# A change to a kernel

A Trainium2 kernel in Tile. Each change is traced through the code before it is run; then its result is given, and at the end why.

## The inputs

The reference program's inputs, by name, type and shape:

~~~text
x: float32 [1, 48, 48, 768]
L0_conv_qkv_w: float32 [768, 2304]
L0_conv_qkv_b: float32 [2304]
L0_conv_proj_w: float32 [768, 768]
L0_conv_proj_b: float32 [768]
L0_conv_rel_pos_h: float32 [95, 64]
L0_conv_rel_pos_w: float32 [95, 64]
L0_conv_ln1_g: float32 [768]
L0_conv_ln1_b: float32 [768]
L0_conv_ln2_g: float32 [768]
L0_conv_ln2_b: float32 [768]
L0_conv_mlp_w1: float32 [768, 3072]
L0_conv_mlp_b1: float32 [3072]
L0_conv_mlp_w2: float32 [3072, 768]
L0_conv_mlp_b2: float32 [768]
L1_conv_w1: float32 [2, 8, 96, 96]
L1_conv_b1: float32 [2, 8, 96]
L1_conv_w2: float32 [2, 8, 96, 96]
L1_conv_b2: float32 [2, 8, 96]
~~~

## The kernel

This version passes the check below. Parts that the changes do not touch are left out, as marked.

~~~python
from contextlib import ExitStack
from functools import partial
import concourse.bass as bass
import concourse.tile as tile
from concourse import mybir
from concourse.bass import ds, ts
from concourse._compat import with_exitstack
F32 = mybir.dt.float32
F32R = mybir.dt.float32r
I32 = mybir.dt.int32
AF = mybir.ActivationFunctionType
ALU = mybir.AluOpType
AX = mybir.AxisListType
PSUM = bass.MemoryType.PSUM
DRAM = bass.MemoryType.DRAM
P = 128
HW = 48
T = HW * HW
NT = T // P
C = 768
NC = C // P
HD = 64
SG = 768
FF = 4 * C
FCH = 256
TB = 768
G = 384
NB = 8
BS = C // NB
CH = C // 2
KW = HW // 2 + 1
LAM = 0.01
LOW = -3.0e38
BIG = 1.0e15
V_LN1G, V_LN1B, V_LN2G, V_LN2B, V_QB, V_KB, V_VB, V_B1 = 0, 6, 12, 18, 24, 30, 36, 42
V_N = V_B1 + FF // P
# ... lines 37 to 62 left out
):
    nc = tc.nc
    def balanced_copy(i, dst, src):
        if i % 2:
            nc.scalar.copy(dst, src)
        else:
            nc.vector.tensor_copy(dst, src)
    const = ctx.enter_context(tc.tile_pool(name="const", bufs=1))
    ident = const.tile([P, P], F32, name="ident")
    nc.sync.dma_start(out=ident, in_=c_ident)
    vec = const.tile([P, V_N], F32, name="vec")
    nc.sync.dma_start(out=vec, in_=vecs)
    eps = const.tile([P, 1], F32, name="eps")
    nc.vector.memset(eps, 1e-5)
    ones = const.tile([P, P], F32, name="ones")
    nc.vector.memset(ones, 1.0)
    def col(i):
        return vec[:, i : i + 1]
    dram = ctx.enter_context(tc.tile_pool(name="scratch", bufs=1, space=DRAM))
    z1 = [dram.tile([HW * 2 * KW, CH], F32, name=f"z1_{k}") for k in range(2)]
    z2 = [dram.tile([HW * 2 * KW, CH], F32, name=f"z2_{k}") for k in range(2)]
    q_d = [dram.tile([P, T], F32, name=f"q_d{i}") for i in range(NC)]
    k_d = [dram.tile([P, T], F32, name=f"k_d{i}") for i in range(NC)]
    v_d = dram.tile([T, C], F32, name="v_d")
    oT = dram.tile([C, T], F32, name="oT")
    big1 = ctx.enter_context(tc.tile_pool(name="big1", bufs=1))
    main = big1.tile([P, NT * C], F32, name="main")
    x1 = main.rearrange("p (t c) -> p t c", t=NT)
    shared = big1.tile([P, NC * TB + 9 * G], F32, name="shared")
    xt = shared[:, : NC * TB].rearrange("p (c t) -> p c t", c=NC)
    xs = shared[:, NC * TB :].rearrange("p (k c t) -> p k c t", k=3, c=3)
    def normalise(pool, src, hat=None, made=None):
        stats = pool.tile([P, 2, 6], F32, name="stats")
        for i in range(2):
            nc.vector.bn_stats(stats[:, i, :], src[:, ts(i, C // 2)])
        mv = pool.tile([P, 2], F32, name="mv")
        nc.vector.bn_aggr(mv, stats.rearrange("p a b -> p (a b)"))
        rstd = pool.tile([P, 1], F32, name="rstd")
        nc.scalar.activation(rstd, mv[:, 1:2], AF.Sqrt, bias=eps)
        nc.vector.reciprocal(rstd, rstd)
        if hat is None:
            hat = pool.tile([P, C], F32, name="hat", bufs=4)
        last = nc.vector.tensor_scalar(hat, src, mv[:, 0:1], rstd, ALU.subtract, ALU.mult)
        if made is not None:
            made.append(last)
        return hat
    def transposed(psum, hats, dst, g, gcol, bcol, tag):
        for c in range(NC):
            tp = psum.tile([P, G], F32, name="tp", tag=tag)
            for i, hat in enumerate(hats):
                nc.tensor.transpose(tp[:, ts(i, P)], hat[:, ts(c, P)], ident)
            if c % 2:
                nc.scalar.activation(
                    dst[:, c, ts(g, G)], tp, AF.Identity, bias=col(bcol + c), scale=col(gcol + c)
                )
            else:
                nc.vector.tensor_scalar(
                    dst[:, c, ts(g, G)], tp, col(gcol + c), col(bcol + c), ALU.mult, ALU.add
                )
    def left(eng, a11, a12, a21, a22, s):
        eng.tensor_tensor(s[0], a21, a22, ALU.add)
        eng.tensor_tensor(s[1], s[0], a11, ALU.subtract)
        eng.tensor_tensor(s[2], a12, s[1], ALU.subtract)
        eng.tensor_tensor(a21, a11, a21, ALU.subtract)
    def right(eng, b11, b12, b21, b22, t):
        eng.tensor_tensor(t[0], b12, b11, ALU.subtract)
        eng.tensor_tensor(t[1], b22, t[0], ALU.subtract)
        eng.tensor_tensor(t[2], b21, t[1], ALU.subtract)
        eng.tensor_tensor(b12, b22, b12, ALU.subtract)
    def sums_of_tokens(xt, xs, piece=None):
        b11, b12, b21, b22 = (xt[:, ds(3 * i, 3), ts(j, G)] for i in range(2) for j in range(2))
        t1, t2, t4 = (xs[:, i] for i in range(3))
        steps = ((t1, b12, b11), (t2, b22, t1), (t4, b21, t2), (b12, b22, b12))
        for i, (dst, a, b) in enumerate(steps):
            if piece is None or piece == min(i, 2):
                nc.vector.tensor_tensor(dst, a, b, ALU.subtract)
    def parts_of_tokens(xt, xs, at=slice(None)):
        blocks = [xt[:, ds(3 * i, 3), ts(j, G)] for i, j in ((0, 0), (1, 0), (0, 1), (1, 1))]
        return [a[:, :, at] for a in (*blocks, *(xs[:, i] for i in range(3)))]
    blocks = x.rearrange("(a h b w) c -> a b h w c", h=8, b=3, w=16)
    def by_rows(a):
        return a.rearrange("p (h b w) -> p b h w", h=8, b=3, w=16)
    def by_blocks(a):
        return a.rearrange("p (b h w) -> p b h w", h=8, b=3, w=16)
    with ExitStack() as flag_scope:
        flag_pool = flag_scope.enter_context(tc.tile_pool(name="flag", bufs=1))
        sums = flag_pool.tile([P, NC * (T // G)], F32, name="sums")
        inverse = flag_pool.tile([P, G], F32, name="inverse")
        nc.vector.memset(inverse, 0.0)
        col_parts = flag_pool.tile([P, 2 * T], F32, name="col_parts")
        col_hi, col_lo = (col_parts[:, ts(i, T)].bitcast(F32R) for i in range(2))
        pw = col_parts.rearrange("p (c f) -> p c f", c=NC)
        with ExitStack() as att:
            cst = att.enter_context(tc.tile_pool(name="att_const", bufs=1))
            relT = cst.tile([P, 2, 2, 112], F32, name="relT")
            select = cst.tile([P, 2, P], F32R, name="select")
            r_pool = att.enter_context(tc.tile_pool(name="att_r", bufs=2))
            b_pool = att.enter_context(tc.tile_pool(name="att_b", bufs=3))
            banks = []
            def small_banks(psum, n):
                banks[:] = [psum.tile([P, G], F32, name=f"small{i}") for i in range(n)]
                for bank in banks:
                    nc.vector.memset(bank, 0.0)
            def small_bank():
                banks.append(banks.pop(0))
                return banks[-1]
            copies = [0]
            def two_parts(hi, lo, src):
                both = shared[:, ds(3 * T + (copies[0] % 2) * G, G)]
                copies[0] += 1
                dims = {f"x{i}": k for i, k in enumerate(src.shape[1:])}
                names = " ".join(dims)
                both = both.rearrange(f"p ({names}) -> p {names}", **dims)
                nc.scalar.copy(both, src)
                nc.scalar.copy(hi, src)
                nc.vector.tensor_tensor(lo, both, hi.bitcast(F32), ALU.subtract)
            heads = {}
            def fetch_values(pr):
                nc.sync.dma_start(
                    out=heads[pr][2], in_=v_d[:, ts(pr, P)].rearrange("(k p) f -> p k f", p=P)
                )
            def fetch(pr, pool=None):
                if pool is None:
                    three = [shared[:, ts(i, T)] for i in range(3)]
                else:
                    three = [pool.tile([P, T], F32, name=name) for name in ("qT", "kT", "v")]
                qT, kT, v = three
                nc.sync.dma_start(out=qT, in_=q_d[pr])
                nc.sync.dma_start(out=kT, in_=k_d[pr])
                heads[pr] = qT, kT, v.rearrange("p (k f) -> p k f", k=NT)
            def columns(pr, i):
                qT = heads[pr][0].rearrange("p (c b h w) -> p b w c h", c=6, b=3, h=8)
                ps = small_bank().rearrange("p (w c h) -> p w c h", w=8, h=8)
                for r in range(8):
                    w = 8 * i + r
                    for j in range(2):
                        nc.tensor.matmul(
                            ps[ds(64 * j, HW), r], relT[:, j, 1, 47 - w : 95 - w],
                            qT[:, w // 16, w % 16], start=True, stop=True,
                        )
                hi, lo = (
# ... lines 204 to 210 left out
            def relative(pr, c):
# ... lines 212 to 221 left out
                row_hi = r_pool.tile([P, G], F32R, name="row_hi")
                row_lo = r_pool.tile([P, G], F32R, name="row_lo")
                two_parts(row_hi, row_lo, hp)
                terms = b_pool.tile([P, 3, 3, G], F32R, name="terms")
# ... lines 226 to 239 left out
            def constants():
                nc.vector.memset(relT, 0.0)
                for j in range(2):
                    nc.sync.dma_start(out=relT[ts(j, 64), j], in_=rel)
                nc.vector.tensor_scalar(relT, relT, HD**0.5, None, ALU.mult)
                raw = shared[:, ds(3 * T + 2 * G, 2 * P)].rearrange("p (a k) -> p a k", a=2)
                for j in range(2):
                    nc.sync.dma_start(out=raw[ts(j, 64)], in_=c_select)
                nc.vector.tensor_copy(select, raw)
            def queries_keys_values(qkv):
                size = 0
                def view(*shape):
                    nonlocal size
                    n = 1
                    for k in shape:
                        n *= k
                    size += n
                    a = main[:, ds(size - n, n)]
                    if len(shape) == 2:
                        return a.rearrange("p (a b) -> p a b", b=shape[1])
                    return a.rearrange("p (a b c) -> p a b c", b=shape[1], c=shape[2])
                xt, xs = view(NC, TB), view(3, 3, G)
                pairs = [(view(NC, 2, P), view(3, 3, P)) for _ in range(2)]
                wpool = qkv.enter_context(tc.tile_pool(name="qkv_w", bufs=1))
                stage = qkv.enter_context(tc.tile_pool(name="qkv_out", bufs=7))
                upool = qkv.enter_context(tc.tile_pool(name="qkv_u", bufs=2))
                ln1 = qkv.enter_context(tc.tile_pool(name="ln1", bufs=3))
                psum = qkv.enter_context(tc.tile_pool(name="ps_qkv", bufs=1, space=PSUM))
                small_banks(qkv.enter_context(tc.tile_pool(name="ps_q", bufs=1, space=PSUM)), 2)
                wv = wpool.tile([P, NC, C], F32, name="wv")
                wvs = wpool.tile([P, 3, 3, CH], F32, name="wvs")
                def weights_of_values(k):
                    nc.sync.dma_start(
                        out=wv[:, :, ts(k, CH)],
                        in_=qkv_w[:, ds(2 * C + k * CH, CH)].rearrange("(c p) f -> p c f", p=P),
                    )
                    if k == 0:
                        return
                    left(
                        nc.gpsimd, wv[:, 0:3, :CH], wv[:, 3:6, :CH], wv[:, 0:3, CH:], wv[:, 3:6, CH:],
                        [wvs[:, i] for i in range(3)],
                    )
                def weights_of(pr, slot, behind=None):
                    w, ws = pairs[slot]
                    for i in range(2):
# ... lines 285 to 288 left out
                        if behind is not None:
                            tc.add_manual_dep(
# ... lines 291 to 302 left out
                def arrive(g):
                    x3 = b_pool.tile([P, 3, C], F32, name="x3", tag="terms")
                    for i in range(3):
                        nc.sync.dma_start(out=x3[:, i], in_=blocks[g, i])
                    arrived[g] = x3
                normalised = []
                def normal(t):
                    x3 = arrived[t // 3]
                    normalise(ln1, x3[:, t % 3], x3[:, t % 3], normalised)
                def channels_first(g):
                    x3 = arrived[g]
                    for c0 in range(0, NC, 2):
                        tp = [psum.tile([P, G], F32, name=f"m{c0 % 4 + j}") for j in range(2)]
# ... lines 316 to 328 left out
                def seven(product):
                    bank = [psum.tile([P, G], F32, name=f"m{i}") for i in range(4)]
                    def made(i, k, first):
                        product(bank[i], k, first)
                        return bank[i]
                    m1 = upool.tile([P, G], F32, name="m1")
                    nc.scalar.copy(m1, made(0, 1, True))
                    u = upool.tile([P, G], F32, name="u")
                    nc.vector.tensor_tensor(u, made(1, 6, True), m1, ALU.add)
                    u7 = upool.tile([P, G], F32, name="u7")
# ... lines 339 to 343 left out
                def queries_and_keys(p, pr, w, ws):
# ... lines 345 to 351 left out
                    def product(bank, k, first):
                        a, b = pairs_of[k]
                        for c in range(3):
                            nc.tensor.matmul(
                                bank, a[:, c, :], b[:, c, :], start=(first and c == 0),
                                stop=(c == 2), skip_group_check=not first,
                            )
                    for i, j, bank, other in seven(product):
                        bias = col((V_QB, V_KB)[i - 1] + pr)
                        o = stage.tile([P, G], F32, name="o")
# ... lines 362 to 368 left out
                def values(p, i):
# ... lines 370 to 378 left out
                    def product(bank, k, first):
                        a, b = pairs_of[k]
                        for c in range(3):
                            nc.tensor.matmul(
                                bank, a[:, c, :], b[:, c, :], start=(first and c == 0),
                                stop=(c == 2), skip_group_check=not first,
                            )
                    for k, j, bank, other in seven(product):
                        o = stage.tile([P, G], F32, name="o")
# ... lines 388 to 437 left out
            with tc.manual_schedule(engines={mybir.EngineType.PE, mybir.EngineType.SP}):
                with ExitStack() as qkv:
                    queries_keys_values(qkv)
                psum = att.enter_context(tc.tile_pool(name="ps_att", bufs=1, space=PSUM))
                small_banks(psum, 1)
                kv_b = att.enter_context(tc.tile_pool(name="att_kv_b", bufs=1))
                o_pool = att.enter_context(tc.tile_pool(name="att_o", bufs=2))
                kv = [None, kv_b]
                exps = main.rearrange("p (n j q) -> p n j q", n=18, j=2)
                RUN = 9
                def scores(pr, c, kt, p):
                    qT, kT = heads[pr][:2]
                    a, b = divmod(kt, 3)
                    sp = psum.tile([P, 2, 512], F32, name="sp", bufs=3)
# ... lines 452 to 464 left out
                def products(op, v, kt0, ps, first):
                    for i in range(first, first + 3):
                        for j in range(2):
                            nc.tensor.matmul(
                                op[ts(j, 64)], v[:, kt0 + i, ts(j, 64)], ps[i][:, j, :],
                                start=(kt0 + i == 0), stop=(kt0 + i == NT - 1),
                            )
                def set_aside(op):
                    ot = o_pool.tile([P, G], F32, name="ot")
                    nc.scalar.copy(ot, op)
                    return ot
                def finish(pr, c, acc, ot):
# ... lines 477 to 482 left out
                    rden = o_pool.tile([P, G], F32, name="rden", bufs=1)
# ... lines 484 to 490 left out
                    o = o_pool.tile([P, G], F32, name="o")
# ... lines 492 to 496 left out
                for n, (pr, c, u) in enumerate(runs):
# ... lines 498 to 503 left out
                    if u == 0:
                        acc = o_pool.tile([P, 2, G], F32, name="acc")
# ... lines 506 to 535 left out
                    if u == 0:
                        op = psum.tile([P, G], F32, name="op")
# ... lines 538 to 543 left out
        ln2 = flag_scope.enter_context(tc.tile_pool(name="ln2", bufs=4))
        for i in range(4):
            ln2.tile([P, C], F32, name="hat")
        pj = flag_scope.enter_context(tc.tile_pool(name="proj", bufs=6))
        def residual(t):
            nc.sync.dma_start(out=x1[:, t, :], in_=x[ts(t, P), :])
            nc.gpsimd.tensor_tensor(x1[:, t, :], x1[:, t, :], pb, ALU.add)
        def outputs(t, og=None):
            if og is None:
                og = pj.tile([P, NC, P], F32, name="og")
            nc.sync.dma_start(out=og, in_=oT[:, ts(t, P)].rearrange("(c p) t -> p c t", p=P))
            return og
        def projected(psum, t, og):
            for k in range(2):
                pp = psum.tile([P, CH], F32, name="pp", tag="o")
                for c in range(NC):
                    nc.tensor.matmul(
                        pp, og[:, c, :], pw[:, c, ts(k, CH)], start=(c == 0), stop=(c == NC - 1)
                    )
                half = x1[:, t, ts(k, CH)]
                nc.vector.tensor_tensor(half, pp, half, ALU.add)
        EARLY = NT // 2
        with tc.tile_pool(name="ps_flag", bufs=1, space=PSUM) as psum, tc.tile_pool(
            name="ps_early", bufs=2, space=PSUM
        ) as psum_early, tc.manual_schedule(engines={mybir.EngineType.PE}):
            early = {t: outputs(t) for t in range(3)}
            pb = pj.tile([P, C], F32, name="pb", bufs=1)
            nc.sync.dma_start(out=pb, in_=proj_b[0, :].partition_broadcast(P))
            b2 = pj.tile([P, C], F32, name="b2_early", bufs=1)
# ... lines 573 to 575 left out
            total = flag_pool.tile([P, 2], F32, name="total")
            nc.vector.tensor_reduce(total[:, 0:1], sums, AX.X, ALU.add)
            nc.vector.tensor_reduce(total[:, 1:2], inverse, AX.X, ALU.add)
            within = flag_pool.tile([P, 2], F32, name="within")
            nc.vector.tensor_scalar(within, total, BIG, None, ALU.is_lt)
            both = flag_pool.tile([P, 1], F32, name="both")
            nc.vector.tensor_tensor(both, within[:, 0:1], within[:, 1:2], ALU.mult)
            for t in range(1, EARLY):
                if t == 2:
                    line = psum.tile([1, P], F32, name="line")
                    nc.tensor.transpose(line, both, ident)
                    all_f = flag_pool.tile([1, 1], F32, name="all_f")
                    nc.vector.tensor_reduce(all_f, line, AX.X, ALU.min)
                    all_i = flag_pool.tile([1, 1], I32, name="all_i")
# ... lines 590 to 596 left out
        with tc.If(safe < 1):
            with ExitStack() as att:
                xnT = main.rearrange("p (c t) -> p c t", c=NC)
                with tc.tile_pool(name="g_ln1", bufs=3) as ln1, tc.tile_pool(
                    name="g_ps_ln1", bufs=2, space=PSUM
                ) as psum:
                    for g in range(T // G):
                        hats = []
                        for i in range(3):
                            xi = ln1.tile([P, C], F32, name="g_xt")
# ... lines 607 to 609 left out
                psum = att.enter_context(tc.tile_pool(name="ps_gen", bufs=2, space=PSUM))
                cst = att.enter_context(tc.tile_pool(name="gen_const", bufs=1))
                w_pool = att.enter_context(tc.tile_pool(name="gen_w", bufs=1))
                q_pool = att.enter_context(tc.tile_pool(name="gen_q", bufs=1))
                p_pool = att.enter_context(tc.tile_pool(name="gen_p", bufs=2))
                s_pool = att.enter_context(tc.tile_pool(name="gen_s", bufs=2))
                relT = cst.tile([HD, 2, 112], F32, name="g_relT")
                nc.sync.dma_start(out=relT, in_=rel)
                kb = cst.tile([P, NC], F32, name="g_kb")
# ... lines 619 to 622 left out
                for pr in range(NC):
                    w3 = []
                    for n, name in enumerate(("g_wq", "g_wk", "g_wv")):
                        w = w_pool.tile([P, NC, P], F32, name=name)
# ... lines 627 to 632 left out
                    vb = w_pool.tile([P, P], F32, name="g_vb")
                    nc.sync.dma_start(out=vb, in_=v_b[0, ts(pr, P)].partition_broadcast(P))
                    for g in range(T // G):
                        kp = psum.tile([P, G], F32, name="g_kp", tag="m")
# ... lines 637 to 649 left out
                    for g in range(T // G):
                        vp = psum.tile([P, 3, P], F32, name="g_vp", tag="m")
# ... lines 652 to 660 left out
                    for sg in range(T // SG):
                        q_aug = [
                            q_pool.tile([112, SG], F32, name=f"q_aug{j}", tag=f"q_aug{j}", bufs=2)
                            for j in range(2)
                        ]
                        for i in range(2):
                            qp = psum.tile([P, G], F32, name="qp", tag="m")
# ... lines 668 to 672 left out
                            nc.scalar.activation(
                                q_aug[0][0:64, ts(i, G)], qp[0:64, :], AF.Identity,
                                bias=vec[0:64, V_QB + pr : V_QB + pr + 1],
                            )
                            nc.vector.tensor_scalar(
                                q_aug[1][0:64, ts(i, G)], qp[64:128, :],
                                vec[64:128, V_QB + pr : V_QB + pr + 1], None, ALU.add,
                            )
                        for i in range(2):
                            hp = psum.tile([P, G], F32, name="g_hp", tag="m")
                            for r in range(8):
                                h = sg * 16 + i * 8 + r
                                for j in range(2):
                                    nc.tensor.matmul(
                                        hp[ts(j, 64), ts(r, HW)],
                                        relT[:, 0, 47 - h : 111 - h],
                                        q_aug[j][0:64, ds((i * 8 + r) * HW, HW)],
                                        start=True, stop=True,
                                    )
                            nc.scalar.copy(q_aug[0][64:112, ts(i, G)], hp[0:48, :])
                            nc.vector.tensor_copy(q_aug[1][64:112, ts(i, G)], hp[64:112, :])
                        rwT = q_pool.tile([P, SG], F32, name="rwT")
                        q_by_w = [q.rearrange("p (h w) -> p w h", w=HW) for q in q_aug]
                        rwT_by_w = rwT.rearrange("p (h w) -> p w h", w=HW)
                        for i in range(2):
                            wp = psum.tile([P, 24, 16], F32, name="g_wp", tag="m")
                            for r in range(24):
                                w = i * 24 + r
                                for j in range(2):
                                    nc.tensor.matmul(
                                        wp[ts(j, 64), r, :],
                                        relT[:, 1, 47 - w : 111 - w],
                                        q_by_w[j][0:64, w, :],
                                        start=True, stop=True,
                                    )
                            balanced_copy(i, rwT_by_w[:, ts(i, 24), :], wp)
                        rw = q_pool.tile([P, SG // P, P], F32, name="rw")
                        for i in range(2):
                            rp = psum.tile([P, 3, P], F32, name="g_rp", tag="m")
                            for k in range(3):
                                nc.tensor.transpose(rp[:, k, :], rwT[:, ts(3 * i + k, P)], ident)
                            balanced_copy(i, rw[:, ts(i, 3), :], rp)
                        for j in range(2):
                            for qt in range(SG // P):
                                s = p_pool.tile([P, T], F32, name="s")
                                mx = s_pool.tile([P, T // G], F32, name="mx")
# ... lines 719 to 721 left out
                                for g in range(T // G):
                                    sp = psum.tile([P, G], F32, name="g_sp", tag="s")
                                    nc.tensor.matmul(
                                        sp, q_aug[j][:, ts(qt, P)], k_aug[j][:, ts(g, G)],
                                        start=True, stop=True,
                                    )
                                    nc.vector.tensor_tensor_reduce(
                                        s[:, ts(g, G)].rearrange("p (a b) -> p a b", b=HW),
                                        sp.rearrange("p (a b) -> p a b", b=HW),
                                        by_col, 1.0, LOW, ALU.add, ALU.max, mx[:, g : g + 1],
                                    )
                                nmx = s_pool.tile([P, 1], F32, name="nmx")
                                nc.vector.tensor_reduce(nmx, mx, AX.X, ALU.max, negate=True)
                                den = s_pool.tile([P, 1], F32, name="g_den")
                                nc.scalar.activation(s, s, AF.Exp, bias=nmx, accum_out=den)
                                rden = s_pool.tile([P, 1], F32, name="rden")
                                nc.vector.reciprocal(rden, den)
                                diag = s_pool.tile([P, P], F32, name="diag")
                                nc.gpsimd.tensor_scalar(diag, ident, rden, None, ALU.mult)
                                op = psum.tile([P, P], F32, name="g_op", tag="o")
                                for kg in range(NT // 3):
                                    tp = psum.tile([P, 3, P], F32, name="tpp", tag="t")
                                    for i in range(3):
                                        nc.tensor.transpose(tp[:, i, :], s[:, ts(3 * kg + i, P)], ident)
                                    pT = s_pool.tile([P, 3, P], F32, name="pT", bufs=4)
                                    balanced_copy(kg, pT, tp)
                                    for i in range(3):
                                        kt = 3 * kg + i
# ... lines 750 to 753 left out
                                bp = psum.tile([P, P], F32, name="bp", tag="m")
                                nc.tensor.matmul(bp, ones, diag, start=True, stop=True)
                                rows = slice(64 * j, 64 * j + 64)
                                bc = s_pool.tile([P, P], F32, name="bc")
                                nc.scalar.copy(bc[rows, :], bp[rows, :])
                                ot = s_pool.tile([P, P], F32, name="ot_g")
                                nc.vector.tensor_tensor(ot[rows, :], op[rows, :], bc[rows, :], ALU.mult)
                                nc.sync.dma_start(
                                    out=oT[ds(pr * P + 64 * j, 64), ds(sg * SG + qt * P, P)],
                                    in_=ot[rows, :],
                                )
            with tc.tile_pool(name="g_ps_proj", bufs=2, space=PSUM) as psum:
# ... lines 766 to 771 left out
        with tc.tile_pool(name="ps_proj", bufs=2, space=PSUM) as psum:
            hats = []
            for t in range(EARLY, NT):
                projected(psum, t, later[t] if t in later else outputs(t))
                n = t - EARLY
                if n < 6:
                    hats.append(normalise(ln2, x1[:, n, :]))
                    nc.gpsimd.tensor_tensor(x1[:, n, :], x1[:, n, :], b2, ALU.add)
                if n in (2, 5):
                    transposed(psum, hats, xt, n // 3, V_LN2G, V_LN2B, tag="t")
                    hats = []
                if n == 5:
                    sums_of_tokens(xt, xs)
    turn = ctx.enter_context(tc.tile_pool(name="turn", bufs=6))
    first_loads = []
    def load_frequencies(half, k0):
        rows = z1[half].rearrange("(r k) c -> r k c", k=KW)
        tiles = []
        for k in range(k0, min(k0 + 4, KW), 2):
            n = min(2, KW - k)
            zi = turn.tile([P, C], F32, name="zi", tag="turn")
            zi = zi[: 2 * HW].rearrange("p (k c) -> p k c", c=CH)
            nc.sync.dma_start(out=zi[:, :n], in_=rows[:, k : k + n, :])
            tiles.append(zi)
        return tiles
    with ExitStack() as mlp:
        bias = mlp.enter_context(tc.tile_pool(name="mlp_const", bufs=1))
        b2 = bias.tile([P, C], F32, name="b2")
        nc.sync.dma_start(out=b2, in_=mlp_b2[0, :].partition_broadcast(P))
        rows_dft = bias.tile([P, 6, 2 * 2 * KW], F32, name="rows_dft")
        nc.sync.dma_start(out=rows_dft, in_=c_rows)
        psum = mlp.enter_context(tc.tile_pool(name="ps_mlp", bufs=1, space=PSUM))
        hpool = mlp.enter_context(tc.tile_pool(name="mlp_h", bufs=2))
        upool = mlp.enter_context(tc.tile_pool(name="mlp_u", bufs=2))
        wpool = mlp.enter_context(tc.tile_pool(name="mlp_w", bufs=2))
        n_f = FF // FCH
        kept = {}
        def hidden(p, n):
            w = wpool.tile([P, NC, FCH], F32, name="w1")
# ... lines 811 to 813 left out
            ws = wpool.tile([P, 3, 3, P], F32, name="w1s")
            a11, a12, a21, a22 = (w[:, ds(3 * j, 3), ts(i, P)] for i in range(2) for j in range(2))
            left(nc.gpsimd, a11, a12, a21, a22, [ws[:, i] for i in range(3)])
            v = wpool.tile([P, 2, C], F32, name="w2")
# ... lines 818 to 820 left out
            vs = wpool.tile([P, 3, CH], F32, name="w2s")
            right(
                nc.gpsimd, v[:, 0, :CH], v[:, 0, CH:], v[:, 1, :CH], v[:, 1, CH:],
                [vs[:, i] for i in range(3)],
            )
            h = hpool.tile([P, 2, TB], F32, name="hT")
            hs = hpool.tile([P, 3, G], F32, name="hs", bufs=1)
            kept[p, n] = h, hs, v, vs
            bank = [psum.tile([P, G], F32, name=f"h{i}") for i in range(4)]
            def product(i, a, b, start):
                for c in range(3):
                    nc.tensor.matmul(
                        bank[i], a[:, c, :], b[:, c, :],
                        start=(start and c == 0), stop=(c == 2), skip_group_check=not start,
                    )
            def gelu(i, k, src):
                nc.scalar.activation(
                    h[:, i, ts(k, G)], src, AF.Gelu, bias=col(V_B1 + 2 * n + i)
                )
            def summed(src, other, name, bufs=2):
                t = upool.tile([P, G], F32, name=name, bufs=bufs)
                nc.vector.tensor_tensor(t, src, other, ALU.add)
                return t
            b11, b21, t3, b22, t1, t2, t4 = parts_of_tokens(xt, xs)
            s1, s2, s4 = (ws[:, i] for i in range(3))
            product(0, a11, b11, True)
            m1 = upool.tile([P, G], F32, name="m1")
            nc.scalar.copy(m1, bank[0])
            product(1, s2, t2, True)
            u = summed(bank[1], m1, "u")
            yield
            product(2, a21, t3, True)
            u7 = summed(bank[2], u, "u7")
            product(3, s1, t1, True)
            gelu(1, 1, summed(bank[3], u7, "c", 3))
            yield
# ... lines 857 to 868 left out
        def added(p, n, i):
            h, hs, v, vs = kept[p, n]
            bank = [psum.tile([P, CH], F32, name=f"o{k}") for k in range(4)]
            if n == 0:
                acc[i] = upool.tile([P, CH], F32, name=f"acc{i}", bufs=1)
# ... lines 874 to 876 left out
            s1, s2, s4 = (hs[:, k, ts(i, P)] for k in range(3))
            b11, t3, b21, b22 = (v[:, f, ts(k, CH)] for f in range(2) for k in range(2))
            t1, t2, t4 = (vs[:, k] for k in range(3))
            t = 2 * (p * 3) + i
            x11, x12, x21, x22 = (
                x1[:, t + 3 * j, ts(k, CH)] for j in range(2) for k in range(2)
            )
            def product(k, a, b, start, *into):
                nc.tensor.matmul(bank[k], a, b, start=start, stop=True, skip_group_check=not start)
                for dst in into:
                    nc.vector.tensor_tensor(dst, bank[k], dst, ALU.add)
            nc.tensor.matmul(bank[0], a11, b11, start=True, stop=True)
            if n == 0:
                nc.vector.tensor_copy(acc[i], bank[0])
            else:
                nc.vector.tensor_tensor(acc[i], bank[0], acc[i], ALU.add)
            product(1, s2, t2, True, acc[i])
            product(2, s3, t3, True, x22)
            product(3, s1, t1, True, x22)
            product(0, a12, b21, False, x11)
            product(2, a22, t4, False, x21)
            product(3, s4, b22, False, x12)
            if n == n_f - 1:
                nc.vector.tensor_tensor(x21, x21, acc[i], ALU.add)
                nc.gpsimd.tensor_tensor(x12, x12, acc[i], ALU.add)
                nc.gpsimd.tensor_tensor(x22, x22, acc[i], ALU.add)
        def rows_forward(p):
            for k in range(2):
                for g in (2 * p, 2 * p + 1):
                    for a, parts in enumerate(((0,), (1, 2), (3, 4), (5,))):
                        zp = psum.tile([2 * 2 * KW, CH], F32, name="zp", tag=f"o{a}")
                        for b in parts:
                            nc.tensor.matmul(
                                zp, rows_dft[:, b, :], x1[:, 3 * g + b // 2, ts(k, CH)],
                                start=(b == parts[0]), stop=(b == parts[-1]),
                            )
                        zt = turn.tile([2 * 2 * KW, CH], F32, name="zt", bufs=8)
                        if p < 2:
                            nc.scalar.copy(zt, zp)
                        else:
                            balanced_copy(a, zt, zp)
                        nc.sync.dma_start(out=z1[k][ts(4 * g + a, 4 * KW), :], in_=zt)
                if (p, k) == (2, 0):
                    first_loads.extend(load_frequencies(0, k0) for k0 in (0, 4))
        hats = {}
        def normalised(p, i):
            t = 6 * p + i
            hats[i] = turn.tile([P, C], F32, name="hat2", tag="turn")
            normalise(upool, x1[:, t, :], hats[i])
            nc.gpsimd.tensor_tensor(x1[:, t, :], x1[:, t, :], b2, ALU.add)
        def turned(piece):
            for i in range(4 * piece, 4 * piece + 4):
                j, c = divmod(i, NC)
                tp = psum.tile([P, G], F32, name="tp2", tag=f"h{i % 4}")
                for k in range(3):
                    nc.tensor.transpose(tp[:, ts(k, P)], hats[3 * j + k][:, ts(c, P)], ident)
                nc.scalar.activation(
                    xt[:, c, ts(j, G)], tp, AF.Identity, bias=col(V_LN2B + c), scale=col(V_LN2G + c)
                )
        with tc.manual_schedule(engines={mybir.EngineType.PE}):
# ... lines 937 to 952 left out
    with ExitStack() as sp:
        psum = sp.enter_context(tc.tile_pool(name="ps_spec", bufs=2, space=PSUM))
        cst = sp.enter_context(tc.tile_pool(name="spec_const", bufs=1))
        zin = sp.enter_context(tc.tile_pool(name="spec_in", bufs=2))
        mid = sp.enter_context(tc.tile_pool(name="spec_mid", bufs=2))
        size = 0
        def view(rows, *shape):
            nonlocal size
            n = 1
            for k in shape:
                n *= k
            size += n
            names = "abc"[: len(shape)]
            dims = dict(zip(names, shape))
            return shared[:rows, ds(size - n, n)].rearrange(
                f"p ({' '.join(names)}) -> p {' '.join(names)}", **dims
            )
# ... lines 970 to 972 left out
        a1n = view(BS, NB, BS)
        irows = view(4 * KW, 6, P)
        icols = view(2 * HW, 2 * HW)
        cols = view(2 * HW, 2 * HW)
        d1 = cst.tile([BS, 2, NB], F32, name="d1")
# ... lines 978 to 986 left out
        nc.sync.dma_start(out=icols, in_=c_icols)
        nc.sync.dma_start(out=irows, in_=c_irows)
        nc.vector.tensor_scalar(a1n, a1[:, 1], -1.0, None, ALU.mult)
        z2_h = [z.rearrange("(r k) c -> r k c", k=KW) for z in z2]
        NBH = NB // 2
        def by_k(a):
            return a.rearrange("p (k h) -> p k h", h=HW)
        class Unit:
            def __init__(self, half, k0):
                self.half, self.k0 = half, k0
                self.nk = min(4, KW - k0)
                self.n = self.nk * HW
                self.zz = []
            def load(self):
                self.zi = first_loads.pop(0) if first_loads else load_frequencies(self.half, self.k0)
            def columns(self, i):
                if i == 0:
                    self.xf = mid.tile([BS, NBH, 2, 4, HW], F32, name="xf")
                if i >= self.nk:
                    return
                fp = psum.tile([BS, NBH, 2, HW], F32, name="fp", tag="f")
                for b in range(NBH):
                    nc.tensor.matmul(
                        fp[:, b].rearrange("p t h -> p (t h)"), self.zi[i // 2][:, i % 2, ts(b, BS)], cols,
                        start=True, stop=True,
                    )
                balanced_copy(i, self.xf[:, :, :, i, :], fp)
            def first(self, i):
                if i == 0:
                    self.o1 = mid.tile([BS, NBH, 4, 3, HW], F32, name="o1")
                b = NBH * self.half + i
                re, im = (
                    self.xf[:, i, t, : self.nk, :].rearrange("p k h -> p (k h)") for t in range(2)
                )
                lp = psum.tile([BS, 2, 4 * HW], F32, name="lp", tag="l")
                for t, (wr, wi) in enumerate(
                    ((a1[:, 0, b], a1n[:, b]), (a1[:, 1, b], a1[:, 0, b]))
                ):
                    nc.tensor.matmul(lp[:, t, : self.n], wr, re, start=True, stop=False)
                    nc.tensor.matmul(lp[:, t, : self.n], wi, im, start=False, stop=True)
                nc.vector.tensor_scalar(
                    self.o1[:, i, : self.nk, 1], by_k(lp[:, 0, : self.n]), d1[:, 0, b : b + 1], 0.0,
                    ALU.add, ALU.max,
                )
                nc.scalar.activation(
                    self.o1[:, i, : self.nk, 2], by_k(lp[:, 1, : self.n]), AF.Relu,
                    bias=d1[:, 1, b : b + 1],
                )
                nc.gpsimd.tensor_scalar(
                    self.o1[:, i, : self.nk, 0], self.o1[:, i, : self.nk, 2], -1.0, None, ALU.mult
                )
            def second(self, i):
                if i >= self.nk:
                    return
                zz = mid.tile([2 * HW, NBH, BS], F32, name="zz", bufs=10)
                self.zz.append(zz)
                blocks_at = NBH * self.half
                mp = psum.tile([2 * HW, NBH, BS], F32, name="mp2", tag="m")
                for e in range(NBH):
                    for t in range(2):
# ... lines 1047 to 1049 left out
                        )
                nc.vector.tensor_tensor(zz, mp, d2[:, ds(blocks_at, NBH)], ALU.add)
                flat = zz.rearrange("p n o -> p (n o)")
                cl = mid.tile([2 * HW, CH], F32, name="cl", bufs=3)
                nc.vector.tensor_scalar(cl, flat, LAM, -LAM, ALU.min, ALU.max)
                nc.gpsimd.tensor_tensor(flat, flat, cl, ALU.subtract)
            def back(self, i):
# ... lines 1057 to 1059 left out
                if i % 2 == 0:
                    self.y = mid.tile([2 * HW, 2, CH], F32, name="y", bufs=3)
                yp = psum.tile([2 * HW, CH], F32, name="yp", tag="y")
                nc.tensor.matmul(
                    yp, icols, zz.rearrange("p n o -> p (n o)"), start=True, stop=True
                )
                balanced_copy(i, self.y[:, i % 2, :], yp)
                if i % 2 or i == self.nk - 1:
                    n = i % 2 + 1
                    nc.sync.dma_start(
                        out=z2_h[self.half][:, ds(self.k0 + i + 1 - n, n), :], in_=self.y[:, :n]
                    )
        def rows_back(half, g):
            zo = zin.tile([4 * KW, 4, CH], F32, name="zo", bufs=3)
            nc.sync.dma_start(
                out=zo, in_=z2[half][ts(g, 16 * KW), :].rearrange("(a p) c -> p a c", a=4)
            )
            yield
            for i in range(3):
                yt = mid.tile([P, CH], F32, name="yt", bufs=4)
                rp = psum.tile([P, CH], F32, name="rps", tag="f")
                for e in range(2):
                    nc.tensor.matmul(
                        rp, irows[:, 2 * i + e, :], zo[:, i + e, :], start=(e == 0), stop=(e == 1)
                    )
                nc.vector.tensor_tensor(yt, rp, x1[:, 3 * g + i, ts(half, CH)], ALU.add)
                nc.sync.dma_start(out=out[ts(3 * g + i, P), ts(half, CH)], in_=yt)
                yield
        units = [Unit(half, k0) for half in range(2) for k0 in range(0, KW, 4)]
        ends = [[rows_back(half, g) for g in range(T // G)] for half in range(2)]
        def pieces(gens):
            for gen in gens:
                yield from gen
        with tc.manual_schedule(engines={mybir.EngineType.PE}):
            first_half = pieces(ends[0])
            for r in range(len(units) + 3):
                if r < len(units):
                    units[r].load()
                for i in range(4):
                    for stage, lag in (("back", 3), ("second", 2), ("first", 1), ("columns", 0)):
                        if 0 <= r - lag < len(units):
                            getattr(units[r - lag], stage)(i)
                    if r > len(units) // 2 + 4:
                        next(first_half, None)
            for _ in first_half:
# ... lines 1105 to 1107 left out
def _constants():
    import numpy as np
    n = HW
    k = np.arange(n)
    ang = 2 * np.pi * ((k[:, None] * k[None, :]) % n) / n
    cos, sin = np.cos(ang) / np.sqrt(n), np.sin(ang) / np.sqrt(n)
    onehot = np.repeat(np.eye(n), n, axis=1)
    select = np.zeros((64, 2, 8, 16))
    for part in range(2):
        for upper in range(2):
            for h in range(8):
                select[16 * part + 8 * upper + h, upper, h, :] = 1.0
        for w in range(16):
            select[32 + 16 * part + w, :, :, w] = 1.0
    fr = np.stack([cos[:, :KW], -sin[:, :KW]], 1).reshape(n, 2 * KW)
    twice = np.full((KW, 1), 2.0)
    twice[[0, KW - 1]] = 1.0
    si = sin[:KW] * twice
    si[[0, KW - 1]] = 0.0
    ir = np.concatenate([cos[:KW] * twice, -si], 0)
    fwd = np.zeros((8 * n, 8 * 2 * KW))
    inv = np.zeros((8 * 2 * KW, 8 * n))
    for r in range(8):
        fwd[r * n : (r + 1) * n, r * 2 * KW : (r + 1) * 2 * KW] = fr
        inv[r * 2 * KW : (r + 1) * 2 * KW, r * n : (r + 1) * n] = ir
    rows = np.zeros((P, 6, 4 * KW))
    irows = np.zeros((4 * KW, 6, P))
    for b in range(6):
        t, a = b // 2, (b + 1) // 2
        rows[:, b] = fwd[t * P : (t + 1) * P, a * 4 * KW : (a + 1) * 4 * KW]
        irows[:, b] = inv[a * 4 * KW : (a + 1) * 4 * KW, t * P : (t + 1) * P]
    cols = np.zeros((n, 2, 2, n))
    cols[:, 0, 0], cols[:, 0, 1] = cos, -sin
    cols[:, 1, 0], cols[:, 1, 1] = sin, cos
    icols = np.zeros((2, n, n, 2))
    icols[0, :, :, 0], icols[1, :, :, 0] = cos, -sin
    icols[0, :, :, 1], icols[1, :, :, 1] = sin, cos
    made = {
        "c_ident": np.eye(P),
        "c_onehot": onehot,
        "c_select": select.reshape(64, 2, P),
        "c_rows": rows,
        "c_cols": cols.reshape(2 * n, 2 * n),
        "c_icols": icols.reshape(2 * n, 2 * n),
        "c_irows": irows,
    }
    return {name: np.ascontiguousarray(a, np.float32) for name, a in made.items()}
def _laid_out(x, given):
    import numpy as np
    w = {name: np.asarray(a) for name, a in given.items()}
    def columns(v):
        return v.reshape(-1, P).T
    vecs = np.concatenate(
        [
            columns(v)
# ... lines 1163 to 1172 left out
    )
    rel = np.zeros((HD, 2, 112), np.float32)
    for i, name in enumerate(("L0_conv_rel_pos_h", "L0_conv_rel_pos_w")):
        rel[:, i, : 2 * HW - 1] = w[name][::-1].T
    arrays = {
        "x": np.asarray(x).reshape(T, C),
        "qkv_w": w["L0_conv_qkv_w"],
        "proj_w": w["L0_conv_proj_w"],
# ... lines 1181 to 1189 left out
        "fw2": w["L1_conv_w2"].transpose(2, 1, 0, 3),
        "fb2": w["L1_conv_b2"].reshape(2, -1),
    }
    return {name: np.ascontiguousarray(a) for name, a in arrays.items()}
def kernel(x, **given):
    import concourse.bacc as _bacc
# ... lines 1196 to 1200 left out
    for name, a in {**_laid_out(x, given), **_constants()}.items():
        arrays[f"in_{name}_dram"] = a
        args.append(
            nc.dram_tensor(
# ... lines 1205 to 1207 left out
    args.append(nc.dram_tensor("out_0_dram", (T, C), F32, kind="ExternalOutput").ap())
    with _tile.TileContext(nc) as tc:
        block_then_afno(tc, *args)
    r = _run(nc, [arrays], core_ids=[0])
    return r.results[0]["out_0_dram"].reshape(1, HW, HW, C)
~~~

## The check

Each version is built for the chip and then run in the instruction-level simulator with its race detector on. The run must end, and the outputs must be finite and agree with the reference within bounds. A version can fail by a data race, a semaphore race, a deadlock, NaN or inf, wrong values, a read of memory that it has not written, or a refusal by the build. The simulator fills memory that was never written with NaN and refuses most reads of bytes that still belong to an earlier tile. Tile gives a tile its slot at its first write; tiles of one tag take their slots in the order in which the code first writes them, while other ready work may be reordered; a deadlock over slots is found when the kernel is built.

## Change 1, to the kernel above

~~~diff
--- before.py
+++ after.py
@@ -903,19 +903,27 @@
         def rows_forward(p):
             for k in range(2):
                 for g in (2 * p, 2 * p + 1):
-                    for a, parts in enumerate(((0,), (1, 2), (3, 4), (5,))):
-                        zp = psum.tile([2 * 2 * KW, CH], F32, name="zp", tag=f"o{a}")
-                        for b in parts:
+                    zp = [
+                        psum.tile([2 * 2 * KW, CH], F32, name="zp", tag=f"o{a}") for a in range(4)
+                    ]
+                    for n, pair in enumerate(
+                        (((0, 0), (1, 1)), ((2, 1), (0, 0)), ((4, 2), (5, 3)), ((5, 3), (3, 2)))
+                    ):
+                        for j, (b, a) in enumerate(pair):
+                            at = ts(j, 64)
                             nc.tensor.matmul(
-                                zp, rows_dft[:, b, :], x1[:, 3 * g + b // 2, ts(k, CH)],
-                                start=(b == parts[0]), stop=(b == parts[-1]),
+                                zp[a], rows_dft[at, b, :], x1[at, 3 * g + b // 2, ts(k, CH)],
+                                start=(n % 2 == 0), stop=(n % 2 == 1),
                             )
-                        zt = turn.tile([2 * 2 * KW, CH], F32, name="zt", bufs=8)
-                        if p < 2:
-                            nc.scalar.copy(zt, zp)
-                        else:
-                            balanced_copy(a, zt, zp)
-                        nc.sync.dma_start(out=z1[k][ts(4 * g + a, 4 * KW), :], in_=zt)
+                        if n % 2 == 0:
+                            continue
+                        for a in (n - 1, n):
+                            zt = turn.tile([2 * 2 * KW, CH], F32, name="zt", bufs=8)
+                            if p < 2:
+                                nc.scalar.copy(zt, zp[a])
+                            else:
+                                balanced_copy(a, zt, zp[a])
+                            nc.sync.dma_start(out=z1[k][ts(4 * g + a, 4 * KW), :], in_=zt)
                 if (p, k) == (2, 0):
                     first_loads.extend(load_frequencies(0, k0) for k0 in (0, 4))
         hats = {}
@@ -1075,14 +1083,24 @@
                 out=zo, in_=z2[half][ts(g, 16 * KW), :].rearrange("(a p) c -> p a c", a=4)
             )
             yield
-            for i in range(3):
+            rp = []
+            for a, pair in enumerate(
+                (((0, 0), (0, 1)), ((1, 0), (0, 1)), ((2, 0), (1, 1)), ((2, 0), (2, 1)))
+            ):
+                if a < 3:
+                    rp.append(psum.tile([P, CH], F32, name="rps", tag="fml"[a]))
+                for i, j in pair:
+                    shared_half = (i, j) in ((0, 1), (2, 0))
+                    nc.tensor.matmul(
+                        rp[i][ts(j, 64)], irows[:, a + i, ts(j, 64)], zo[:, a, :],
+                        start=(not shared_half or a % 2 == 0),
+                        stop=(not shared_half or a % 2 == 1), skip_group_check=shared_half,
+                    )
+                if a == 0:
+                    continue
+                i = a - 1
                 yt = mid.tile([P, CH], F32, name="yt", bufs=4)
-                rp = psum.tile([P, CH], F32, name="rps", tag="f")
-                for e in range(2):
-                    nc.tensor.matmul(
-                        rp, irows[:, 2 * i + e, :], zo[:, i + e, :], start=(e == 0), stop=(e == 1)
-                    )
-                nc.vector.tensor_tensor(yt, rp, x1[:, 3 * g + i, ts(half, CH)], ALU.add)
+                nc.vector.tensor_tensor(yt, rp[i], x1[:, 3 * g + i, ts(half, CH)], ALU.add)
                 nc.sync.dma_start(out=out[ts(3 * g + i, P), ts(half, CH)], in_=yt)
                 yield
         units = [Unit(half, k0) for half in range(2) for k0 in range(0, KW, 4)]
~~~

### Trace

1. The diff, in order.
- Hunk 1, `rows_forward`: four `zp` tiles (tags `o0`..`o3`, pool `ps_mlp`, bufs=1) are made up front. Six matmuls over 128 partitions become eight over 64 partitions, `rows_dft[at, b, :]` against `x1[at, 3 * g + b // 2, ...]`, with flags from `n % 2`. Copies and `z1` stores follow at n = 1 and n = 3.
- Hunk 2, `rows_back`: `rp` becomes three PSUM tiles with tags `f`, `m`, `l` (pool `ps_spec`, bufs=2). Eight matmuls write 64-partition halves from `irows[:, a + i, ts(j, 64)]` and `zo[:, a, :]`. The add and the `out` store follow at a = 1, 2, 3.

2. What the constants hold. `4 * KW` = 100 and one image row has 48 tokens. `rows[:, b] = fwd[t*128:(t+1)*128, a*100:(a+1)*100]` with t = b // 2, a = (b + 1) // 2. `fwd` is block diagonal, so column block a is nonzero only for tokens 96a..96a+95 of the 384.
- a = 0: tokens 0..95, b = 0, partitions 0..95, both halves.
- a = 1: tokens 96..191, b = 1 partitions 96..127 (half 1) and b = 2 partitions 0..63 (half 0).
- a = 2: tokens 192..287, b = 3 partitions 64..127 (half 1) and b = 4 partitions 0..31 (half 0).
- a = 3: tokens 288..383, b = 5 partitions 32..127, both halves.
Eight (b, half) pieces are needed in all.

3. Does the new table cover them? j is the half.
- n = 0, start: zp[0] gets b0 half 0; zp[1] gets b1 half 1.
- n = 1, stop: zp[1] gets b2 half 0; zp[0] gets b0 half 1.
- n = 2, start: zp[2] gets b4 half 0; zp[3] gets b5 half 1.
- n = 3, stop: zp[3] gets b5 half 0; zp[2] gets b3 half 1.
This is the list of step 2, each piece once. The dropped pieces (b1 half 0, b2 half 1, b3 half 0, b4 half 1) multiply zeros of `fwd`. The token tile `3 * g + b // 2` is tile t of group g. For g = 5, b = 5 it is 17, the last of NT = 18.

4. Flags in hunk 1. Each `zp[a]` gets one `start=True` and then one `stop=True`, over the same 100 partitions and 384 columns (1536 bytes, one bank). The tags differ, so no start clears another tile's bits. Copies come after n = 1 for a = 0, 1 and after n = 3 for a = 2, 3, when both writes are issued. The store index `4 * g + a` is as before.

5. Can two row tiles write one bank at once? `lhsT` and `rhs` both start at partition 64j, so j picks the row tile, and the two operands agree. The Trainium skill, "PSUM — Partial Sum Buffer", warns that different row tiles may not access one bank at the same time and that software must synchronise them. Under Tile two TensorE instructions get queue order only, so the order matters. For one g the order as (bank, row) is: (o0, 0), (o1, 64), (o1, 0), (o0, 64), (o2, 0), (o3, 64), (o3, 0), (o2, 64).
- Within a pair the banks differ.
- Across pairs, the second matmul (zp[1], row 64, start) is followed directly by the third (zp[1], row 0, accumulate): same bank, same partitions 0..99, different row tile.
- The sixth and seventh do the same on zp[3].

6. Does anything hold the third matmul back until the second completes? No copy, wait or `add_manual_dep` is printed between them; `if n % 2 == 0: continue` skips all other work. `rows_dft` is resident and `x1` was finished earlier, so no data wait need fall between them. The Trainium skill, "TensorE: Matmul & The Clock Gate", states that matmuls on different row groups run concurrently, starting about 4 ns apart, and end in program order. The third matmul's row tile 0 was used by the first matmul, so it can start only as that one ends. The second started about 4 ns after the first and ends about that much later, so this is a timing margin and not an ordering. The fourth (zp[0], row 64) against the first (zp[0], row 0) has two matmuls between, again with no semaphore. In the old code every matmul used all 128 rows, so this hazard is new. The call of `rows_forward` lies in the left-out lines 937 to 952, under `manual_schedule` for PE; the order inside the function is printed.

7. Slots in hunk 1. Tags `o0`..`o3` have one slot each and are shared with `bank` in `added`. For g + 1, zp[0] waits on the copy of the earlier zp[0], which needs only matmuls already issued and a `zt` slot (bufs=8), freed by its DMA. No cycle forms, and the bank count stays at h0..h3 plus o0..o3 = 8.

8. Values in hunk 2. `irows[:, b]` maps block a to token tile t, and b = a + i gives (t, a) = (0,0), (0,1), (1,1), (1,2), (2,2), (2,3) for b = 0..5.
- rp[0] half 0, tokens 0..63: a = 0 only, b = 0. Present.
- rp[0] half 1, tokens 64..127: a = 0 (b0, start) and a = 1 (b1, stop). Present.
- rp[1] half 0, tokens 128..191: a = 1, b = 2. Half 1, tokens 192..255: a = 2, b = 3.
- rp[2] half 0, tokens 256..319: a = 2 (b4, start) and a = 3 (b5, stop). Half 1, tokens 320..383: a = 3, b5.
`rp[1]` is appended at a = 1 and `rp[2]` at a = 2, each before first use. The reads at a = 1, 2, 3 take rp[0], rp[1], rp[2], each with both halves complete.

9. Written-bits in hunk 2. At a = 0, (0,0) starts on quadrants 0-1 and (0,1) on quadrants 2-3 of one bank; a start clears only the quadrants written, so the open group on half 1 survives until a = 1. At a = 3, (2,0) accumulates first and (2,1) starts on quadrants 2-3. All these matmuls start at row partition 0 with K = 100, so they are column tiles on disjoint partitions and raise no row-tile conflict.

10. Slots in hunk 2. Tags `f`, `l`, `m`, `y` at two slots give 8 banks; `lp` is 2·192·4 = 1536 bytes and `rps` also 1536. Two of the yields come after a = 1, when rp[1] (tag `m`) is half written, and after a = 2, when rp[2] (tag `l`) is half written. Each holds one of two slots across a yield while `second` or `first` cycles through the other, released by vector and scalar reads that do not depend on the held tile. With 14 units, `next` runs for r > 11; half 0's units finish `back` at r = 9. No deadlock shows, provided lines 1105 to 1107 drain the second half in turn; they are left out.

11. Weighing. Arithmetic, flags, shapes and slots close in both hunks. One fault stands: back-to-back TensorE writes from row tiles 64 and 0 into the bank of `zp[1]`, and again `zp[3]`, with only queue order between them. It is met at the first call of `rows_forward`, before hunk 2 runs. The detector is expected to report it as a PSUM bank conflict. A pass remains possible if it counts the reuse of row tile 0 as ordering.

Verdict before the run: it fails with a data race (chance of passing: 36 in 100).

### Result

The version failed with a data race.

~~~text
PsumBankConflict: PSUM bank conflict (core 0): PE WRITE(zp_36815) and the earlier PE WRITE(zp_36815) both use PSUM bank 5, partitions 0-31, and nothing orders them: the earlier instruction is PE instruction #6582 and engine PE is only synchronized with PE instructions through #6578. PSUM collision: two Tensor Engine matmuls from different row tiles (stationary operands at SBUF partitions 64 and 0, tiling mode 64x128) write the same PSUM bank quadrant (partitions 0-99 and 0-99) without ordering. The PE array runs different row tiles of one tiling mode concurrently; on trn2 this is NRT error 1004 (PSUM_COLLISION) at 4 or more fp32 columns per matmul and silently wrong sums at 1-2 columns.
Prior Instruction I-36819 :  PE Matmult out=[dt.float32@zp_36815_set:[[384, 100], [1, 384]]] in=[dt.float32@main_89_set+884736:[[13824, 64], [1, 384]], dt.float32@rows_dft_35276_set+38500:[[600, 64], [1, 100]]] start_tensor_calc=True stop_tensor_calc=False tile_size=(64, 128) tile_position=(64, 0) 
Current Instruction I-36820 :  PE Matmult out=[dt.float32@zp_36815_set:[[384, 100], [1, 384]]] in=[dt.float32@main_89_set+768:[[13824, 64], [1, 384]], dt.float32@rows_dft_35276_set+200:[[600, 64], [1, 100]]] start_tensor_calc=False stop_tensor_calc=True tile_size=(64, 128) tile_position=(0, 0) 
~~~

## Trying a fix

Steps 5 and 6 found it: I-36819 (row tile 64, `zp[1]`) and I-36820 (row tile 0) write bank 5, partitions 0-99, with PE synchronised only through #6578, before #6582. Each row tile needs its own PSUM tile, for all four `zp`, with partial sums added outside PSUM.

~~~diff
--- before.py
+++ after.py
@@ -904,7 +904,5 @@
             for k in range(2):
                 for g in (2 * p, 2 * p + 1):
-                    zp = [
-                        psum.tile([2 * 2 * KW, CH], F32, name="zp", tag=f"o{a}") for a in range(4)
-                    ]
+                    zt = {}
                     for n, pair in enumerate(
                         (((0, 0), (1, 1)), ((2, 1), (0, 0)), ((4, 2), (5, 3)), ((5, 3), (3, 2)))
@@ -912,17 +910,22 @@
                         for j, (b, a) in enumerate(pair):
                             at = ts(j, 64)
+                            zp = psum.tile(
+                                [2 * 2 * KW, CH], F32, name="zp", tag=f"o{n % 2 * 2 + j}"
+                            )
                             nc.tensor.matmul(
-                                zp[a], rows_dft[at, b, :], x1[at, 3 * g + b // 2, ts(k, CH)],
-                                start=(n % 2 == 0), stop=(n % 2 == 1),
+                                zp, rows_dft[at, b, :], x1[at, 3 * g + b // 2, ts(k, CH)],
+                                start=True, stop=True,
                             )
-                        if n % 2 == 0:
-                            continue
-                        for a in (n - 1, n):
-                            zt = turn.tile([2 * 2 * KW, CH], F32, name="zt", bufs=8)
+                            if n % 2:
+                                nc.vector.tensor_tensor(zt[a], zp, zt[a], ALU.add)
+                                nc.sync.dma_start(
+                                    out=z1[k][ts(4 * g + a, 4 * KW), :], in_=zt[a]
+                                )
+                                continue
+                            zt[a] = turn.tile([2 * 2 * KW, CH], F32, name="zt", bufs=8)
                             if p < 2:
-                                nc.scalar.copy(zt, zp[a])
+                                nc.scalar.copy(zt[a], zp)
                             else:
-                                balanced_copy(a, zt, zp[a])
-                            nc.sync.dma_start(out=z1[k][ts(4 * g + a, 4 * KW), :], in_=zt)
+                                balanced_copy(a, zt[a], zp)
                 if (p, k) == (2, 0):
                     first_loads.extend(load_frequencies(0, k0) for k0 in (0, 4))
~~~

Within `rows_forward`, tags `o0` and `o2` now take only row tile 0, `o1` and `o3` only row tile 64, and each reuse waits for the copy or add that read the bank. The tags stay at four banks. Each `zt` lives from copy to store, four per g against eight slots, so no cycle forms. The remaining risk is hunk 2, which the first run never reached: its column halves, open groups and tiles held across yields. Chance of passing: 83 in 100.

The patched version passed the check.

The run confirms the cure in the simulator. The patched version was not run on a chip. In `rows_forward` it gives up PSUM accumulation, adding four vector adds in each pass of the `g` loop, and n = 2 and 3 wait for earlier bank reads. "Each row tile needs its own PSUM tile" overstates: a real wait would also do. Hunk 2 ran unchanged but was not tested alone.

## Why change 1 failed

Two TensorE writes from different row tiles of one tiling mode into one bank quadrant must be ordered by software; queue order does not do it. The rule is in the message and in the Trainium skill, "PSUM — Partial Sum Buffer". The original loop was safe because its matmuls took all 128 partitions.

A chip can be harmed, since nothing holds the two writes apart: both sources give error 1004 from 4 fp32 columns, and these matmuls write 384.

The trace in hindsight. Step 5 decided it by naming the second and third matmuls on `zp[1]`, the pair reported.

Step 6 said that the third matmul "can start only as that one ends", but one matmul's fill can overlap the drain of the one before it. The step also rested on left-out lines for `x1` being "finished earlier". Step 10 rested on the left-out drain of the second half.

The first result settles the doubt of step 11: reuse of row tile 0 is not counted as ordering. The further pairs on `zp[3]`, `zp[0]` and `zp[2]` were not reported, as the run stopped first; the patched version has none of them. It keeps the new `rows_back` as the change wrote it, so its pass agrees with steps 8 to 10, in the simulator only.

To carry over. When a matmul's contraction is split into partition slices that fall on different row tiles, such as those starting at 0 and 64 here, list the bank, row tile and tiling mode of each matmul in issue order, and check that no two different row tiles of one tiling mode write one bank quadrant with only queue order between them.
